# A change to a kernel

A Trainium2 kernel in raw Bass. Each change is traced through the code before it is run; then its result is given, and at the end why.

## The inputs

From the reference program:

~~~python
kernel_name = 'mk_adaln_d2_jaxref_r8_19e8a1'
~~~

The reference program's inputs, by name, type and shape:

~~~text
L0_attn_x: float32 [1, 2048, 128]
L0_attn_ln_w: float32 [4, 128]
L0_attn_ln_b: float32 [4, 128]
L0_attn_log_dt: float32 [4, 128]
L0_attn_A_re_log: float32 [4, 128, 32]
L0_attn_A_im: float32 [4, 128, 32]
L0_attn_C_re: float32 [4, 128, 32]
L0_attn_C_im: float32 [4, 128, 32]
L0_attn_D_skip: float32 [4, 128]
L0_attn_W_out: float32 [4, 256, 128]
L0_attn_b_out: float32 [4, 256]
L0_ffn_P_w: float32 [64, 128]
L0_ffn_U1: float32 [12, 64]
L0_ffn_U2: float32 [12, 64]
L0_ffn_U3: float32 [12, 64]
L0_ffn_W1: float32 [12, 512, 128]
L0_ffn_W2: float32 [12, 128, 512]
L0_ffn_b2: float32 [12, 128]
L0_c: float32 [1, 128]
L0_wmod: float32 [128, 768]
L1_attn_Wq: float32 [128, 128]
L1_attn_Wf: float32 [128, 128]
L1_attn_Wi: float32 [128, 128]
L1_attn_Wo: float32 [128, 128]
L1_ffn_wqkv: float32 [2, 128, 1536]
L1_ffn_q_scale: float32 [2, 64]
L1_ffn_k_scale: float32 [2, 64]
L1_ffn_wo: float32 [2, 512, 128]
L1_ffn_ln_g: float32 [2, 128]
L1_ffn_ln_b: float32 [2, 128]
L1_ffn_w1: float32 [2, 128, 682]
L1_ffn_b1: float32 [2, 682]
L1_ffn_w2: float32 [2, 341, 128]
L1_ffn_b2: float32 [2, 128]
L1_c: float32 [1, 128]
L1_wmod: float32 [128, 768]
~~~

## The kernel

This version passes the check below. Parts that the changes do not touch are left out, as marked.

~~~python
import math
from contextlib import ExitStack
import numpy as np
import concourse.bass as bass
from concourse import mybir
STAGE = "full"
F32 = mybir.dt.float32
F32R = mybir.dt.float32r
ALU = mybir.AluOpType
ACT = mybir.ActivationFunctionType
AX = mybir.AxisListType
P = 128
N_TOK = 2048
TILES = N_TOK // P
BLOCKS = N_TOK // 512
EPS_LN = 1e-5
S4_LAYERS = 4
MODES = 32
GROUPS = P // MODES
HG = P // GROUPS
CHUNK = 64
# ... lines 22 to 31 left out
PIECES = 4
# ... lines 33 to 38 left out
DEPTH, HEADS, HEAD_DIM, WINDOW = 2, 8, 64, 64
# ... lines 40 to 44 left out
def rotary_tables():
    half = np.arange(0, HEAD_DIM, 2, dtype=np.float32)
# ... lines 47 to 51 left out
    scale = base[None, :] ** power[:, None]
# ... lines 53 to 84 left out
def program(nc, dram, out, stage):
    ctx = ExitStack()
    with ctx:
        sems = {}
        def sem(name):
            if name not in sems:
                sems[name] = ctx.enter_context(nc.semaphore(name))
            return sems[name]
        KEPT, MAIN, ARENA = 4608, 32768, 53000
        kept = ctx.enter_context(nc.sbuf_tensor("kept", [P, KEPT], F32))
        with nc.sbuf_tensor("main", [P, MAIN], F32) as main:
# ... lines 96 to 106 left out
        bank = [ctx.enter_context(nc.psum_tensor(f"bank{i}", [P, 512], F32)) for i in range(8)]
# ... lines 108 to 120 left out
        def keep(*dims, parts=P):
            n = int(np.prod(dims))
            for start, end, tensor in stretches:
                if top[0] < end < top[0] + n:
                    top[0] = end
            at = top[0]
            top[0] += n
            return carve(at, *dims, parts=parts)
# ... lines 129 to 131 left out
        hT = keep(N_TOK)
        ident = keep(P)
# ... lines 134 to 136 left out
        mod = keep(12)
        one_plus = keep(12)
# ... lines 139 to 141 left out
        neg_half = keep(TILES)
        stats = keep(TILES, 6)
        mean_var = keep(TILES, 2)
# ... lines 145 to 151 stand in the diff
        tp = keep(P, CHUNK)
        wmod_sb = tp.rearrange("p a b -> p (a b)")[:, 0:2 * 768].rearrange("p (a b) -> p a b", a=2)
        back = keep(HG, 2, P, parts=CHUNK)
        pow_re = keep(HG, CHUNK)
        pow_im = keep(HG, CHUNK)
        k_re = keep(HG, CHUNK)
        k_im = keep(HG, CHUNK)
        b_re, b_im = (k_re.rearrange("p a b -> p (a b)")[:, i * HG * CHUNKS:(i + 1) * HG * CHUNKS].rearrange("p (h c) -> p h c", c=CHUNKS) for i in (0, 1))
        s_a, s_b = (k_im.rearrange("p a b -> p (a b)")[:, i * HG * CHUNKS:(i + 1) * HG * CHUNKS].rearrange("p (h c) -> p h c", c=CHUNKS) for i in (0, 1))
        z_tok = keep(TILES, P)
# ... lines 162 to 209 left out
        moe_norm = keep(TILES, P)
# ... lines 211 to 221 left out
        gla_norm = keep(TILES, P)
# ... lines 223 to 254 left out
        ff_norm = carve(at_heads, TILES, P)
# ... lines 256 to 275 left out
        LN_A, LN_B, LN_C, LN_D = 0, 1 + S4_LAYERS, 2 + S4_LAYERS, 3 + S4_LAYERS
        LN_S4, LN_FF = 1, 4 + S4_LAYERS
        def going_back(n):
            return n if isinstance(n, int) and n == LN_A else n - S4_LAYERS
        def ln_pe_tokens(pe, src, written=None, base=0):
            for b in range(BLOCKS):
                if written is not None:
                    pe.wait_ge(sem(written), base + b + 1)
                for t in range(4):
                    c = 4 * b + t
                    last = nc.tensor.transpose(bank[b][:, t * P:(t + 1) * P], src[:, c * P:(c + 1) * P], ident)
# ... lines 287 to 324 stand in the diff
                                     bias=bias, scale=scale).then_inc(sem(out_name), 1)
        CLOSE, FAR = slice(0, NEAR), slice(NEAR, N_EXP)
# ... lines 327 to 341 left out
        def s4_dve_powers(dve, chain, G):
# ... lines 343 to 382 left out
            V.tensor_tensor(c2_im, s5, s6, ALU.add).then_inc(sem("s4_coef"), 1)
            dve.wait_ge(sem("s4_coef"), G + 1)
            V.tensor_tensor(four(pow_re), hi(anc_re), lo(anc_re), ALU.mult)
            link(V.tensor_tensor(four(k_re), hi(anc_im), lo(anc_im), ALU.mult))
            V.tensor_tensor(pow_re, pow_re, k_re, ALU.subtract).then_inc(sem("s4_pow_re"), 1)
            dve.wait_ge(sem("s4_pow_re"), G + 1)
            V.tensor_tensor(k_re, pow_re, c2_re.unsqueeze(2).to_broadcast([P, HG, CHUNK]), ALU.mult).then_inc(sem("s4_k_re"), 1)
        def s4_dve_layer(dve, chain, L, more):
            V = nc.vector
            link = chain.link
            if more:
# ... lines 394 to 407 stand in the diff
                    last = V.scalar_tensor_tensor(zu[0:CHUNK, :, 2 * c + half], z_tok[r, c, :], rstd[r, c:c + 1],
                                                  ln_wb[r, 1, :], ALU.mult, ALU.add)
# ... lines 410 to 412 left out
            for k in range(PIECES):
                dve.wait_ge(sem("s4_in_ps"), L * PIECES + k + 1)
# ... lines 415 to 441 left out
            dve.wait_ge(sem("s4_y"), L * PIECES + PIECES)
            V.transpose(yT, glu_sig).then_inc(sem("s4_yT"), 1)
            for b in range(BLOCKS):
                dve.wait_ge(sem("s4_sig"), L * BLOCKS + b + 1)
                sl = slice(512 * b, 512 * b + 512)
                link(V.scalar_tensor_tensor(glu_sig[:, sl], bank[4 + 2 * (b % 2)][:, :], b_out[:, 0:1],
                                            glu_sig[:, sl], ALU.add, ALU.mult))
# ... lines 449 to 477 stand in the diff
                        last = T.matmul(bank[k][32 * g:32 * g + 32, 2 * MODES * (hh % PIECE):2 * MODES * (hh % PIECE + 1)],
                                        zu[0:CHUNK, HG * g + hh, :], back[:, hh, :, 32 * g:32 * g + 32], start=True, stop=True)
                last.then_inc(sem("s4_in_ps"), 1)
# ... lines 481 to 487 stand in the diff
                        last = T.matmul(bank[4 + k][32 * g:32 * g + 32, CHUNK * (hh % PIECE):CHUNK * (hh % PIECE + 1)],
                                        zu[:, HG * g + hh, :], tp[:, HG * g + hh, :], start=True, stop=True)
                last.then_inc(sem("s4_y_ps"), 1)
            pe.wait_ge(sem("s4_y_ps"), (L + 1) * PIECES)
            pe.sem_inc(sem("s4_tp_free"), 1)
            pe.wait_ge(sem("s4_yT"), L + 1)
            for b in range(BLOCKS):
                if b >= 2:
                    pe.wait_ge(sem("s4_h"), L * BLOCKS + b - 1)
# ... lines 497 to 500 left out
        def s4_act_magnitudes(act, G):
            A = nc.scalar
            act.wait_ge(sem("s4_prm_in"), G * 16 + 16)
            A.activation(exps, prm[:, 0:2, :], ACT.Exp).then_inc(sem("s4_exps"), 1)
# ... lines 505 to 507 left out
            A.activation(mag, mag, ACT.Exp).then_inc(sem("s4_mag"), 1)
        def s4_act_decay(act, G):
            nc.scalar.activation(r_chunk, dta[:, 0, :], ACT.Exp, scale=float(CHUNK)).then_inc(sem("s4_mag"), 1)
        def s4_act_sines(act, G, which, done):
            A = nc.scalar
            act.wait_ge(sem("s4_theta"), G + 1)
            A.activation(sn[:, :, which], theta[:, :, which], ACT.Sin)
            A.activation(turns[:, :, which], theta[:, :, which], ACT.Sin, scale=0.5).then_inc(sem(done), 1)
            act.wait_ge(sem(done), G * 3 + 1)
            A.activation(theta[:, :, which], turns[:, :, which], ACT.Square).then_inc(sem(done), 1)
            act.wait_ge(sem(done), G * 3 + 2)
            A.activation(cosn[:, :, which], theta[:, :, which], ACT.Copy, scale=-2.0, bias=1.0).then_inc(sem(done), 1)
        def s4_act_layer(act, L, more):
# ... lines 521 to 535 stand in the diff
            if more:
                s4_act_sines(act, L + 1, CLOSE, "s4_sin")
# ... lines 538 to 540 left out
            for k in range(PIECES):
                act.wait_ge(sem("s4_y_ps"), L * PIECES + k + 1)
                A.activation(y_act.rearrange("p i h -> p h i")[:, PIECE * k:PIECE * (k + 1), :],
                             bank[4 + k][:, :].rearrange("p (h i) -> p h i", i=CHUNK)[:, :, ::-1],
                             ACT.Gelu_apprx_tanh).then_inc(sem("s4_y"), 1)
            act.wait_ge(sem("s4_yT"), L + 1)
            for b in range(BLOCKS):
                act.wait_ge(sem("s4_glu_ps"), L * BLOCKS + b + 1)
                A.activation(glu_sig[:, 512 * b:512 * b + 512], bank[5 + 2 * (b % 2)][:, :],
                             ACT.Sigmoid, bias=b_out[:, 1:2]).then_inc(sem("s4_sig"), 1)
        def s4_pool_powers(pool, chain, G):
            G_ = nc.gpsimd
# ... lines 553 to 555 left out
            G_.tensor_tensor(pow_im, pow_im, k_im, ALU.add).then_inc(sem("s4_pow_im"), 1)
            pool.wait_ge(sem("s4_coef"), G + 1)
            pool.wait_ge(sem("s4_pow_im"), G + 1)
            G_.tensor_tensor(k_im, pow_im, small[9].unsqueeze(2).to_broadcast([P, HG, CHUNK]), ALU.mult).then_inc(sem("s4_k_im"), 1)
# ... lines 560 to 565 left out
            G_.tensor_tensor(g_re, phi_c, c2r, ALU.mult)
            G_.tensor_tensor(g_im, phi_c, c2i, ALU.mult)
            G_.tensor_tensor(g_x, phi_s, c2i, ALU.mult)
            chain.link(G_.tensor_tensor(g_y, phi_s, c2r, ALU.mult))
            G_.tensor_tensor(g_re, g_re, g_x, ALU.subtract)
            G_.tensor_tensor(g_im, g_im, g_y, ALU.add).then_inc(sem("s4_phases"), 1)
        def s4_pool_angles(pool, chain, G):
            G_ = nc.gpsimd
# ... lines 574 to 580 stand in the diff
            link(G_.tensor_scalar(turns, theta, 1.0 / (2 * math.pi), MAGIC, ALU.mult, ALU.add))
            G_.tensor_scalar(turns, turns, MAGIC, None, ALU.subtract).then_inc(sem("s4_turns"), 1)
# ... lines 583 to 586 left out
        def s4_sp_layer(sp, L, first, more):
            whole = (lambda x: x) if isinstance(L, int) else sp.snap
# ... lines 589 to 595 stand in the diff
                sp.dma_start(prm, dram["prm"][L + 1]).then_inc(sem("s4_prm_in"), 16)
            if not first:
                sp.wait_ge(sem("s4_h"), h)
                turn()
            for dst, name in ((skip, "skip"), (ln_wb, "ln_wb"), (w_out, "w_out"), (b_out, "b_out")):
                sp.dma_start(dst, dram[name][L]).then_inc(sem("s4_layer_in"), 16)
            for name in ("s4_tp_free", "s4_pow_re", "s4_pow_im"):
                sp.wait_ge(sem(name), one)
                turn()
# ... lines 605 to 608 left out
            sp.wait_ge(sem("s4_k_rows"), rows)
            turn()
            sp.dma_start(k_pad[:, 0:CHUNK].rearrange("(g h) m -> g h m", g=GROUPS), k_rows).then_inc(sem("s4_k_out"), 16)
            sp.wait_ge(sem("s4_k_out"), k_out)
            turn()
            for g in range(GROUPS):
                src = bass.AP(tensor=k_pad.tensor, offset=g * HG * 2 * CHUNK, ap=[[1, CHUNK], [2 * CHUNK, HG], [1, CHUNK]])
                sp.dma_start(tp[0:CHUNK, HG * g:HG * (g + 1), :], src).then_inc(sem("s4_toep_in"), 16)
            sp.wait_ge(sem("s4_u"), one)
            turn()
            for ri, src in ((0, u_re), (1, u_im)):
                for g in range(GROUPS):
                    at = CHUNK + MODES * ri
# ... lines 622 to 628 stand in the diff
            act.wait_ge(sem("moe_shifted"), 1)
            A.activation(weight, logit, ACT.Exp).then_inc(sem("moe_exp"), 1)
            act.wait_ge(sem("moe_w2_in"), 16)
            for e in range(EXPERTS):
                A.activation(w2_high_s[:, e], w2_low[:, e], ACT.Copy).then_inc(sem("moe_w2_high"), 1)
            def high(b, e):
                act.wait_ge(sem("moe_raw"), b * EXPERTS + e + 1)
                A.activation(x_high_s[:, e % AHEAD, :], x_low[:, e % AHEAD, :], ACT.Copy).then_inc(sem("moe_x_high"), 1)
            def block_of_tokens(b, more):
                for e in range(AHEAD, EXPERTS):
                    high(b, e)
                for m in range(HID_CHUNKS):
                    act.wait_ge(sem("moe_h"), b * HID_CHUNKS + m + 1)
                    A.activation(hid_low[:, m, :], bank[m][:, :], ACT.Gelu)
                    A.activation(hid_high_s[:, m, :], bank[m][:, :], ACT.Gelu).then_inc(sem("moe_hid_high"), 1)
# ... lines 644 to 651 left out
        def moe_dve(dve, link):
# ... lines 653 to 663 left out
            half = TILES // 2
# ... lines 665 to 677 left out
            link(V.tensor_scalar(room, room, -1.0, float(TOP), ALU.mult, ALU.add))
            link(V.tensor_tensor(g3(ranks), g3(ranks), room.unsqueeze(2).to_broadcast(wide), ALU.is_le))
            link(V.tensor_tensor(equal, equal, ranks, ALU.mult))
            link(V.tensor_tensor(above, above, equal, ALU.add))
            dve.wait_ge(sem("moe_exp"), 1)
            link(V.tensor_tensor(weight, weight, above, ALU.mult))
            link(V.tensor_reduce(total, g3(weight), AX.X, ALU.add))
            link(V.reciprocal(total, total))
            V.tensor_tensor(g3(weight), g3(weight), total.unsqueeze(2).to_broadcast(wide), ALU.mult).then_inc(sem("moe_weight"), 1)
# ... lines 687 to 693 stand in the diff
                dve.sem_inc(sem(name), n)
            def raw(b, e):
# ... lines 696 to 700 left out
                cols = slice(512 * b, 512 * b + 512) if isinstance(b, int) else bass.ts(b, 512)
                V.tensor_tensor(x_low[:, e % AHEAD, :], hT[:, cols], share1[:, e, :], ALU.mult).then_inc(sem("moe_raw"), 1)
# ... lines 703 to 706 left out
            def block_of_tokens(b, more):
# ... lines 708 to 712 left out
                dve.sem_inc(sem("moe_share_free1"), 1)
# ... lines 714 to 732 left out
                dve.sem_inc(sem("moe_share_free2"), 1)
# ... lines 734 to 737 left out
                V.scalar_tensor_tensor(xT[:, cols], y_acc, gate[:, 5:6], xT[:, cols],
                                       ALU.mult, ALU.add).then_inc(sem("moe_x"), 1)
# ... lines 740 to 749 left out
        def moe_pe(pe):
            T = nc.tensor
            pe.wait_ge(sem("x_s4"), BLOCKS)
            ln_pe_tokens(pe, xT)
# ... lines 754 to 760 stand in the diff
                pe.wait_ge(sem("moe_addr"), c // 4 + 1)
                last = T.matmul(bank[4 + c // half][:, 36 * (c % half):36 * (c % half) + 36],
                                addr[:, c * P:(c + 1) * P], u_sb, start=True, stop=True)
                if c % half == half - 1:
                    last.then_inc(sem("moe_logit_ps"), 1)
            pe.wait_ge(sem("moe_weight"), 1)
            for c in range(TILES):
                last = T.transpose(bank[c // 4][0:36, (c % 4) * P:(c % 4 + 1) * P], weight[:, c, :], ident)
# ... lines 769 to 776 left out
            with pe.Fori(0, BLOCKS) as b:
                for e in range(EXPERTS):
# ... lines 779 to 785 left out
                    if e == EXPERTS - 1:
                        pe.wait_ge(sem("moe_h"), b * HID_CHUNKS + HID_CHUNKS)
                        pe.sem_inc(sem("moe_x_used"), 1)
# ... lines 789 to 803 left out
                for e in range(2, EXPERTS):
                    pe.wait_ge(sem("moe_y_read"), b * EXPERTS + e + 1)
                    for m in range(HID_CHUNKS):
                        last = output(e, m)
# ... lines 808 to 814 stand in the diff
                    c, j = 2 * k + i // 2, i % 2
                    last = A.activation(soft[:, c, j, :], bank[k][:, i * P:(i + 1) * P], ACT.Exp,
                                        bias=neg_max[:, c, j:j + 1], accum_out=soft_sum[:, c, j:j + 1])
                last.then_inc(sem("gla_exp"), 1)
            for b in range(BLOCKS):
                act.wait_ge(sem("gla_T_ps"), 2 * b + 2)
                sl = slice(512 * b, 512 * b + 512)
                A.activation(keepT[:, sl], bank[2 * b % 8 + 1][:, :], ACT.Copy)
                A.activation(kT[:, sl], bank[2 * b % 8 + 1][:, :], ACT.Copy, scale=-1.0, bias=1.0).then_inc(sem("gla_k"), 1)
        def gla_dve(dve, link):
# ... lines 825 to 843 left out
            for v in range(LIN_DIM):
# ... lines 845 to 852 left out
                V.tensor_tensor_scan(state[i], keepT, kv[i], 0.0, ALU.mult, ALU.add).then_inc(sem("gla_state"), 1)
            for b in range(BLOCKS):
                dve.wait_ge(sem("gla_o_ps"), b + 1)
                sl = slice(512 * b, 512 * b + 512)
                V.scalar_tensor_tensor(xT[:, sl], bank[4 + b][:, :], gate[:, 8:9], xT[:, sl], ALU.mult, ALU.add).then_inc(sem("gla_x"), 1)
        def gla_pe(pe):
            T = nc.tensor
            pe.wait_ge(sem("moe_x"), BLOCKS + 1)
# ... lines 861 to 867 stand in the diff
                    last.then_inc(sem("gla_logit_ps"), 1)
            pe.wait_ge(sem("gla_exp"), 8)
            for b in range(BLOCKS):
                pe.wait_ge(sem("gla_soft"), 2 * b + 2)
                for j in range(2):
                    for t in range(4):
                        last = T.transpose(bank[2 * b + j][:, t * P:(t + 1) * P], soft[:, 4 * b + t, j, :], ident)
                    last.then_inc(sem("gla_T_ps"), 1)
            def values(v):
                for b in range(BLOCKS):
                    if v:
                        pe.wait_ge(sem("gla_kv"), BLOCKS * (v - 1) + b + 1)
                    T.matmul(bank[b][:, :], wi_sb[:, v, :], hT[:, 512 * b:512 * b + 512], start=True, stop=True).then_inc(sem("gla_v_ps"), 1)
# ... lines 881 to 893 left out
                    last.then_inc(sem("gla_read_used"), 1)
        PROJECTED = ((0, 1, 2), (3, 6, 7))
# ... lines 896 to 902 stand in the diff
                        q, k, v = PROJECTED[c % 2]
                        act.wait_ge(sem("ff_qk_ps"), L * TILES + c + 1)
                        if c >= 2:
                            act.wait_ge(sem("ff_norm2"), L * TILES + c - 1)
                        A.activation(squares[:, 2 * (c % 2)], bank[q][:, :], ACT.Square).then_inc(sem("ff_sq"), 1)
                        A.activation(squares[:, 2 * (c % 2) + 1], bank[k][:, :], ACT.Square).then_inc(sem("ff_sq"), 1)
                    if c:
                        act.wait_ge(sem("ff_norm2"), L * TILES + c)
                        A.activation(norms[:, c - 1], norms[:, c - 1], ACT.Sqrt).then_inc(sem("ff_norm"), 1)
                    if c < TILES:
# ... lines 913 to 915 left out
                        A.activation(v_tok[:, c, :], bank[v][:, :], ACT.Copy).then_inc(sem("ff_v"), 1)
                    if c:
                        for name, dst, bk in (("q", qhT, 4), ("k", khT, 5)):
                            act.wait_ge(sem(f"ff_{name}T_ps"), L * TILES + c)
                            A.activation(dst[:, :, (c - 1) * P:c * P], bank[bk][:, :].rearrange("p (j t) -> p j t", j=4),
                                         ACT.Copy).then_inc(sem(f"ff_{name}T"), 1)
                def exponentials(c):
                    act.wait_ge(sem("at_bias"), L * TILES + c + 1)
                    first = WINDOW if c == 0 else 0
                    for h in range(HEADS):
                        i = HEADS * (c % 2) + h
                        A.activation(scores[:, i, first:KEYS], scores[:, i, first:KEYS], ACT.Exp,
                                     scale=row_scale[:, c % 2, h:h + 1], bias=row_bias[:, c % 2, h:h + 1],
                                     accum_out=row_sum[:, c % 2, h:h + 1]).then_inc(sem("at_exp"), 1)
                exponentials(0)
                for c in range(TILES):
# ... lines 932 to 934 left out
                    A.activation(probsT[:, 4:8, :], bank[4][:, :].rearrange("p (a b) -> p a b", a=4), ACT.Copy).then_inc(sem("at_PT_act"), 1)
                    act.wait_ge(sem("at_o_ps"), L * TILES + c + 1)
                    if c % 4 == 0 and c:
# ... lines 938 to 943 stand in the diff
                                 scale=cols[:, 7:8]).then_inc(sem("ff_nT"), 1)
                n = len(FF_CHUNKS)
                for b in range(BLOCKS):
                    for i, (at, size) in enumerate(FF_CHUNKS):
# ... lines 948 to 951 left out
                        A.activation(ff_g[0:size, i, :], bank[FF_BANKS[i][1]][0:size, :], ACT.Gelu,
                                     bias=cols[0:size, 3 + i:4 + i]).then_inc(sem("ff_gelu"), 1)
        def ff_dve(dve, chain):
            V = nc.vector
# ... lines 956 to 962 stand in the diff
            def shift(name):
                V.memset(sT[HEAD_DIM:P, 0:1], 0.0)
                V.tensor_copy(sT[0:HEAD_DIM, :], hT[0:HEAD_DIM, :])
                V.tensor_copy(sT[HEAD_DIM:P, 1:N_TOK], hT[HEAD_DIM:P, 0:N_TOK - 1]).then_inc(sem(name), 1)
            with dve.Fori(0, DEPTH) as L:
                chain.body(L, FF_DVE_LINKS)
                shift("ff_s")
                dve.wait_ge(sem("ff_tables"), L + 1)
                for c in range(TILES + 1):
                    i = c % 2
                    for j, dst in ((0, q_rot), (1, k_rot)):
# ... lines 974 to 985 left out
                        if j == 1 and c:
                            dve.wait_ge(sem("ff_norm"), L * TILES + c)
# ... lines 988 to 994 left out
                dve.sem_inc(sem("ff_wqkv_free"), 1)
                def masked(c, ks):
                    i = c % 2
                    first = WINDOW if c == 0 else 0
                    if c >= 2:
                        dve.wait_ge(sem("at_P"), L * TILES + c - 1)
                    for k in ks:
# ... lines 1002 to 1004 left out
                        V.tensor_tensor(scores[:, h0:h0 + 3:2, first:KEYS], s2[:, :, first:KEYS],
                                        mask_sb[:, first:KEYS].unsqueeze(1).to_broadcast([P, 2, KEYS - first]),
                                        ALU.add).then_inc(sem("at_s"), 1)
                def maxima(c):
                    i = c % 2
                    first = WINDOW if c == 0 else 0
# ... lines 1011 to 1019 left out
                def attended(b):
                    dve.wait_ge(sem("at_wo_ps"), L * BLOCKS + b + 1)
                    sl = slice(512 * b, 512 * b + 512)
                    V.tensor_tensor(hT[:, sl], hT[:, sl], bank[5][:, :], ALU.add).then_inc(sem("at_h"), 1)
# ... lines 1024 to 1050 left out
                dve.sem_inc(sem("ff_tables_free"), 1)
# ... lines 1052 to 1054 left out
                def fed(b):
                    dve.wait_ge(sem("ff_y_ps"), L * BLOCKS + b + 1)
                    sl = slice(512 * b, 512 * b + 512)
                    V.scalar_tensor_tensor(hT[:, sl], bank[4 + b % 2][:, :], cols[:, 6:7], hT[:, sl], ALU.add, ALU.add).then_inc(sem("ff_x"), 1)
                for b in range(BLOCKS):
                    for i, (at, size) in enumerate(FF_CHUNKS):
                        k = n * b + i
                        dve.wait_ge(sem("ff_gelu"), L * n * BLOCKS + k + 1)
                        V.scalar_tensor_tensor(ff_h[0:size, n * (b % 2) + i, :], bank[FF_BANKS[i][0]][0:size, :], cols[0:size, i:i + 1],
                                               ff_g[0:size, i, :], ALU.add, ALU.mult).then_inc(sem("ff_act"), 1)
# ... lines 1065 to 1068 left out
                dve.sem_inc(sem("ff_w_free"), 1)
            chain.leave(DEPTH)
            for b in range(BLOCKS):
                sl = slice(512 * b, 512 * b + 512)
                V.scalar_tensor_tensor(xT[:, sl], hT[:, sl], gate[:, 11:12], xT[:, sl], ALU.mult, ALU.add).then_inc(sem("x_ff"), 1)
        def ff_pe(pe):
            T = nc.tensor
# ... lines 1076 to 1082 stand in the diff
                def project(c):
                    q, k, v = PROJECTED[c % 2]
# ... lines 1085 to 1105 left out
                def score(c, ks):
                    first = WINDOW if c == 0 else 0
# ... lines 1108 to 1192 left out
        def _(sp):
            sp.dma_start(ident, dram["ident"]).then_inc(sem("consts_in"), 16)
# ... lines 1195 to 1200 left out
            sp.dma_start(k_pad[:, CHUNK:2 * CHUNK], k_im[:, 0, :]).then_inc(sem("s4_zero_out"), 16)
# ... lines 1202 to 1206 left out
            if stage != "s4d":
                sp.wait_ge(sem("x_s4"), BLOCKS)
                for dst, name in ((pw_sb, "pw"), (u_sb, "u"), (b2_sb, "b2")):
                    sp.dma_start(dst, dram[name]).then_inc(sem("moe_consts_in"), 16)
# ... lines 1211 to 1214 left out
                sp.wait_ge(sem("moe_wT_out"), 16)
                with sp.Fori(0, BLOCKS) as b:
# ... lines 1217 to 1223 stand in the diff
                sp.wait_ge(sem("moe_x"), BLOCKS + 1)
                for dst, name in ((wqf_sb, "wqf"), (wi_sb, "wi"), (wo8_sb, "wo8")):
                    sp.dma_start(dst, dram[name]).then_inc(sem("gla_w_in"), 16)
            if stage == "full":
                sp.wait_ge(sem("gla_x"), BLOCKS)
                sp.dma_start(mask_sb, dram["mask"]).then_inc(sem("ff_consts_in"), 16)
# ... lines 1230 to 1243 stand in the diff
            sp.dma_start(out.rearrange("o (c i) d -> i (o c) d", i=P), ff_norm).then_inc(sem("stored"), 16)
            sp.wait_ge(sem("stored"), 16)
# ... lines 1246 to 1276 stand in the diff
                    if v >= 2:
# ... lines 1278 to 1284 stand in the diff
                    for i in range(4):
                        row = qk_rows[:, i, :].unsqueeze(1).to_broadcast([P, TILES, HEAD_DIM])
                        last = nc.gpsimd.tensor_tensor(scaled[:, i], scaled[:, i], row, ALU.mult)
                    last.then_inc(sem("ff_tables"), 1)
                    for c in range(TILES + 1):
# ... lines 1290 to 1295 left out
                        if c < TILES:
                            i = c % 2
                            pool.wait_ge(sem("ff_rot"), L * 2 * TILES + 2 * c + 1)
                            nc.gpsimd.tensor_tensor(q_rot[:, i], q_rot[:, i], rot_tmp[:, 2 * i], ALU.add).then_inc(sem("ff_q"), 1)
                            pool.wait_ge(sem("ff_rot"), L * 2 * TILES + 2 * c + 2)
                            chain.mark(nc.gpsimd.tensor_tensor(k_rot[:, i], k_rot[:, i], rot_tmp[:, 2 * i + 1], ALU.add))
                    for c in range(TILES):
# ... lines 1303 to 1305 left out
                        two = slice(HEADS * (c % 2), HEADS * (c % 2 + 1))
                        inv = lambda n: row_inv[:, c % 2].unsqueeze(2).to_broadcast([P, HEADS, n])
                        if c:
                            nc.gpsimd.tensor_tensor(probs_before.rearrange("p (h j) -> p h j", j=WINDOW)[:, two],
# ... lines 1310 to 1316 stand in the diff
            act.wait_ge(sem("consts_in"), 48)
            nc.scalar.activation(cond_sig, cond, ACT.Sigmoid).then_inc(sem("cond_sig"), 1)
            act.wait_ge(sem("mod_ready"), 1)
            s4_act_magnitudes(act, 0)
# ... lines 1321 to 1327 stand in the diff
            if stage != "s4d":
                moe_act(act)
# ... lines 1330 to 1333 left out
            for b in range(BLOCKS):
                act.wait_ge(sem("result_ps"), b + 1)
                nc.scalar.activation(ff_norm[:, 4 * b:4 * b + 4, :], bank[b][:, :].rearrange("p (a b) -> p a b", a=4), ACT.Copy).then_inc(sem("result"), 1)
        @block.vector
        def _(dve):
# ... lines 1339 to 1351 left out
            V.scalar_tensor_tensor(gate, mod_sign, -1.0, mod_abs, ALU.add, ALU.mult).then_inc(sem("mod_ready"), 1)
# ... lines 1353 to 1363 left out
            dve.wait_ge(sem("s4_h"), S4_LAYERS * BLOCKS)
            for b in range(BLOCKS):
                sl = slice(512 * b, 512 * b + 512)
                V.scalar_tensor_tensor(xT[:, sl], hT[:, sl], gate[:, 2:3], xT[:, sl], ALU.mult, ALU.add).then_inc(sem("x_s4"), 1)
# ... lines 1368 to 1375 left out
        def _(pe):
# ... lines 1377 to 1383 left out
            pe.sem_inc(sem("s4_tp_free"), 1)
# ... lines 1385 to 1473 left out
~~~

## The check

Each version is built for the chip and then run in the instruction-level simulator with its race detector on. The run must end, and the outputs must be finite and agree with the reference within bounds. A version can fail by a data race, a semaphore race, a deadlock, NaN or inf, wrong values, a read of memory that it has not written, or a refusal by the build. The simulator fills memory that was never written with NaN and refuses most reads of bytes that still belong to an earlier tile. The race detector takes semaphore waits and drains, with what follows from them, as order. Queue order serves between TensorE's matmuls and transposes, except in the row-tile case below; on another engine it does not order a compute instruction's write after an earlier compute instruction's read, whatever the distance. It also counts as data races, when nothing orders them, two engines on one PSUM bank and 32-partition quadrant, reads included; two matmuls from different row tiles of one tiling mode into one bank and quadrant; and two Pool instructions in which different Q7 cores both read or both write the same 16 partitions, the cores being counted from each operand's start partition. A wait on an engine's compute instruction covers its earlier compute instructions. Most reads of SBUF or PSUM bytes last written under another tensor's name are refused, padding included.

## Change 1, to the kernel above

~~~diff
--- before.py
+++ after.py
@@ -145,7 +145,10 @@
         rstd = keep(TILES)
         var_eps = keep(TILES)
         eps_col = keep(TILES)
-        turn_mark = keep(3)
+        neg_mean = keep(TILES // 2)
+        neg_one = keep(TILES // 2)
+        shift = keep(TILES // 2)
+        turn_mark = keep(4)
         pool_mark = keep(1)
         top[0] = phase_base = KEPT
         zu = keep(P, CHUNKS)
@@ -287,38 +290,55 @@
                 last.then_inc(sem("ln_tokens"), 1)
         def ln_pe_back(pe, n, normed):
             for b in range(BLOCKS):
-                pe.wait_ge(sem("ln_normed"), going_back(n) * BLOCKS + b + 1)
+                pe.wait_ge(sem("ln_normed" if b < 2 else "ln_normed_act"), going_back(n) * 2 + b % 2 + 1)
                 for t in range(4):
                     c = 4 * b + t
                     last = nc.tensor.transpose(bank[4 + b][:, t * P:(t + 1) * P], normed[:, c, :], ident)
                 last.then_inc(sem("ln_back"), 1)
         def ln_dve_stats(dve, n):
-            for b in range(BLOCKS):
-                dve.wait_ge(sem("ln_tokens"), n * BLOCKS + b + 1)
-                for t in range(4):
-                    c = 4 * b + t
-                    nc.vector.bn_stats(stats[:, c, :], bank[b][:, t * P:(t + 1) * P]).then_inc(sem("ln_stats"), 1)
-            dve.wait_ge(sem("ln_stats"), n * TILES + TILES)
-            nc.vector.memset(turn_mark[:, 0:1], 0.0)
-            for c in range(TILES):
-                nc.vector.bn_aggr(mean_var[:, c, :], stats[:, c, :]).then_inc(sem("ln_aggr"), 1)
+            for half in range(2):
+                for b in (2 * half, 2 * half + 1):
+                    dve.wait_ge(sem("ln_tokens"), n * BLOCKS + b + 1)
+                    for t in range(4):
+                        c = 4 * b + t
+                        nc.vector.bn_stats(stats[:, c, :], bank[b][:, t * P:(t + 1) * P]).then_inc(sem("ln_stats"), 1)
+                dve.wait_ge(sem("ln_stats"), n * TILES + 8 * (half + 1))
+                nc.vector.memset(turn_mark[:, half:half + 1], 0.0)
+                for c in range(8 * half, 8 * half + 8):
+                    nc.vector.bn_aggr(mean_var[:, c, :], stats[:, c, :]).then_inc(sem("ln_aggr"), 1)
         def ln_dve(dve, n, normed):
             ln_dve_stats(dve, n)
-            dve.wait_ge(sem("ln_rstd"), n + 1)
-            for b in range(BLOCKS):
+            dve.wait_ge(sem("ln_rstd"), n * 2 + 1)
+            for b in range(2):
                 for t in range(4):
                     c = 4 * b + t
                     last = nc.vector.tensor_scalar(normed[:, c, :], bank[b][:, t * P:(t + 1) * P],
                                                    mean_var[:, c, 0:1], rstd[:, c:c + 1],
                                                    ALU.subtract, ALU.mult)
-                    if t == 3:
-                        last.then_inc(sem("ln_normed"), 1)
-        def ln_pool(pool, n):
-            pool.wait_ge(sem("ln_aggr"), n * TILES + TILES)
-            nc.gpsimd.tensor_tensor(var_eps, mean_var[:, :, 1], eps_col, ALU.add).then_inc(sem("ln_eps"), 1)
-            pool.wait_ge(sem("ln_eps"), n + 1)
-            nc.gpsimd.tensor_tensor(rstd, var_eps, neg_half, ALU.pow).then_inc(sem("ln_rstd"), 1)
-        def ln_act(act, n, out_name, dst, scale, bias):
+                last.then_inc(sem("ln_normed"), 1)
+        def ln_pool(pool, n, shared):
+            G_ = nc.gpsimd
+            for half in range(2):
+                tiles = slice(8 * half, 8 * half + 8)
+                pool.wait_ge(sem("ln_aggr"), n * TILES + 8 * (half + 1))
+                G_.tensor_tensor(var_eps[:, tiles], mean_var[:, tiles, 1], eps_col[:, tiles], ALU.add).then_inc(sem("ln_eps"), 1)
+                if half and shared:
+                    G_.tensor_tensor(neg_mean, mean_var[:, tiles, 0], neg_one, ALU.mult)
+                pool.wait_ge(sem("ln_eps"), n * 2 + half + 1)
+                G_.tensor_tensor(rstd[:, tiles], var_eps[:, tiles], neg_half[:, tiles], ALU.pow).then_inc(sem("ln_rstd"), 1)
+            if shared:
+                pool.wait_ge(sem("ln_rstd"), n * 2 + 2)
+                G_.tensor_tensor(shift, neg_mean, rstd[:, tiles], ALU.mult).then_inc(sem("ln_shift"), 1)
+        def ln_act_normalise(act, n, normed):
+            act.wait_ge(sem("ln_shift"), going_back(n) + 1)
+            for b in (2, 3):
+                for t in range(4):
+                    c = 4 * b + t
+                    last = nc.scalar.activation(normed[:, c, :], bank[b][:, t * P:(t + 1) * P], ACT.Identity,
+                                                bias=shift[:, c - 8:c - 7], scale=rstd[:, c:c + 1])
+                last.then_inc(sem("ln_normed_act"), 1)
+        def ln_act(act, n, normed, out_name, dst, scale, bias):
+            ln_act_normalise(act, n, normed)
             for b in range(BLOCKS):
                 act.wait_ge(sem("ln_back"), going_back(n) * BLOCKS + b + 1)
                 nc.scalar.activation(dst[:, 512 * b:512 * b + 512], bank[4 + b][:, :], ACT.Identity,
@@ -394,14 +414,14 @@
                 s4_dve_angles(dve, L + 1)
             ln_dve_stats(dve, LN_S4 + L)
             dve.wait_ge(sem("s4_layer_in"), L * 64 + 64)
-            V.memset(turn_mark[:, 1:2], 0.0)
+            V.memset(turn_mark[:, 2:3], 0.0)
             dve.wait_ge(sem("ln_aggr"), (LN_S4 + L + 1) * TILES)
             for c in range(TILES):
                 last = V.scalar_tensor_tensor(z_tok[:, c, :], bank[c // 4][:, (c % 4) * P:(c % 4 + 1) * P], mean_var[:, c, 0:1],
                                               ln_wb[:, 0, :], ALU.subtract, ALU.mult)
             link(last)
-            dve.wait_ge(sem("ln_rstd"), LN_S4 + L + 1)
-            V.memset(turn_mark[:, 2:3], 0.0)
+            dve.wait_ge(sem("ln_rstd"), (LN_S4 + L) * 2 + 2)
+            V.memset(turn_mark[:, 3:4], 0.0)
             for c in range(TILES):
                 for half in range(2):
                     r = slice(CHUNK * half, CHUNK * half + CHUNK)
@@ -449,29 +469,30 @@
                 V.tensor_tensor(hT[:, sl], hT[:, sl], glu_sig[:, sl], ALU.add).then_inc(sem("s4_h"), 1)
         def s4_pe_layer(pe, L, first):
             T = nc.tensor
-            ln_pe_tokens(pe, hT, "lnA_out" if first else "s4_h", 0 if first else (L - 1) * BLOCKS)
-            pe.wait_ge(sem("s4_pow_re"), L + 1)
-            pe.wait_ge(sem("s4_pow_im"), L + 1)
-            pe.sem_inc(sem("pe_turn"), 1)
-            for q in range(HG // 2):
-                if q >= 4:
-                    pe.wait_ge(sem("s4_back"), L * (HG // 2) + q - 3)
-                    pe.sem_inc(sem("pe_turn"), 1)
-                for i in range(4):
-                    last = T.transpose(bank[4 + q % 4][0:CHUNK, i * P:(i + 1) * P], (pow_re, pow_im)[i % 2][:, 2 * q + i // 2, :], ident)
-                last.then_inc(sem("s4_back_ps"), 1)
+            ln_pe_tokens(pe, hT, "ln_out" if first else "s4_h", 0 if first else (L - 1) * BLOCKS)
             pe.wait_ge(sem("s4_k_re"), L + 1)
             pe.wait_ge(sem("s4_k_im"), L + 1)
             for k in range(PIECES):
-                pe.wait_ge(sem("s4_back"), L * (HG // 2) + HG // 2 - 3 + k)
                 T.matmul(bank[4 + k][0:GROUPS, :], sel[:, 0, :], k_re[:, PIECE * k:PIECE * (k + 1), :], start=True, stop=False)
                 T.matmul(bank[4 + k][0:GROUPS, :], sel[:, 1, :], k_im[:, PIECE * k:PIECE * (k + 1), :], start=False, stop=True).then_inc(sem("s4_k_ps"), 1)
             pe.wait_ge(sem("s4_k_rows"), L * (PIECES + 1) + 1)
             pe.wait_ge(sem("s4_layer_in"), L * 64 + 64)
             T.matmul(bank[4][0:GROUPS, 0:HG], sel[:, 0, :], small[8], start=True, stop=False)
             T.matmul(bank[4][0:GROUPS, 0:HG], ident[0:GROUPS, 0:GROUPS], skip, start=False, stop=True).then_inc(sem("s4_k_ps"), 1)
+            pe.wait_ge(sem("s4_pow_re"), L + 1)
+            pe.wait_ge(sem("s4_pow_im"), L + 1)
+            pe.sem_inc(sem("turn"), 1)
+            for q in range(HG // 2):
+                if q >= 4:
+                    pe.wait_ge(sem("s4_back"), L * (HG // 2) + q - 3)
+                else:
+                    pe.wait_ge(sem("s4_k_rows"), L * (PIECES + 1) + (q + 1 if q else PIECES + 1))
+                pe.sem_inc(sem("turn"), 1)
+                for i in range(4):
+                    last = T.transpose(bank[4 + q % 4][0:CHUNK, i * P:(i + 1) * P], (pow_re, pow_im)[i % 2][:, 2 * q + i // 2, :], ident)
+                last.then_inc(sem("s4_back_ps"), 1)
             pe.wait_ge(sem("s4_z"), L + 1)
-            pe.sem_inc(sem("pe_turn"), 1)
+            pe.sem_inc(sem("turn"), 1)
             for k in range(PIECES):
                 for hh in range(PIECE * k, PIECE * (k + 1)):
                     for g in range(GROUPS):
@@ -481,7 +502,7 @@
             pe.wait_ge(sem("s4_toep_in"), L * 16 * PIECES + 16 * PIECES)
             pe.wait_ge(sem("s4_pow_moved"), L * 128 + 128)
             pe.wait_ge(sem("s4_u_moved"), L * 128 + 128)
-            pe.wait_ge(sem("s4_k_rows"), (L + 1) * (PIECES + 1))
+            pe.wait_ge(sem("s4_back"), (L + 1) * (HG // 2))
             for k in range(PIECES):
                 for hh in range(PIECE * k, PIECE * (k + 1)):
                     for g in range(GROUPS):
@@ -521,15 +542,15 @@
             A = nc.scalar
             if more:
                 s4_act_magnitudes(act, L + 1)
-            for q in range(HG // 2):
-                act.wait_ge(sem("s4_back_ps"), L * (HG // 2) + q + 1)
-                A.activation(back[:, 2 * q:2 * q + 2], bank[4 + q % 4][0:CHUNK, :].rearrange("p (a b c) -> p a b c", a=2, b=2), ACT.Copy).then_inc(sem("s4_back"), 1)
             for k in range(PIECES):
                 act.wait_ge(sem("s4_k_ps"), L * (PIECES + 1) + k + 1)
                 src = bank[4 + k][0:GROUPS, :].rearrange("p (a b) -> p a b", a=PIECE)
                 A.activation(k_rows[:, PIECE * k:PIECE * (k + 1), 0:CHUNK - 1], src[:, :, 1:CHUNK], ACT.Copy).then_inc(sem("s4_k_rows"), 1)
             act.wait_ge(sem("s4_k_ps"), (L + 1) * (PIECES + 1))
             A.activation(k_rows[:, :, CHUNK - 1], bank[4][0:GROUPS, 0:HG], ACT.Copy).then_inc(sem("s4_k_rows"), 1)
+            for q in range(HG // 2):
+                act.wait_ge(sem("s4_back_ps"), L * (HG // 2) + q + 1)
+                A.activation(back[:, 2 * q:2 * q + 2], bank[4 + q % 4][0:CHUNK, :].rearrange("p (a b c) -> p a b c", a=2, b=2), ACT.Copy).then_inc(sem("s4_back"), 1)
             if more:
                 act.wait_ge(sem("s4_phases"), L + 1)
                 s4_act_decay(act, L + 1)
@@ -574,7 +595,7 @@
             wide = [P, HG, N_EXP]
             def link(instruction):
                 chain.link(instruction)
-                pool.sem_inc(sem("pool_turn"), 1)
+                pool.sem_inc(sem("turn"), 1)
             pool.wait_ge(sem("s4_dta"), G + 1)
             link(G_.tensor_tensor(theta, dta[:, 1, :].unsqueeze(2).to_broadcast(wide),
                                   expo.unsqueeze(1).to_broadcast(wide), ALU.mult))
@@ -589,7 +610,7 @@
             one, rows, k_out = whole(L + 1), whole((L + 1) * (PIECES + 1)), whole(L * 16 + 16)
             toep_in, h = whole(L * 16 * PIECES), L if first else whole(L * BLOCKS)
             def turn():
-                sp.sem_inc(sem("sp_turn"), 1)
+                sp.sem_inc(sem("turn"), 1)
             if more:
                 sp.wait_ge(sem("s4_coef"), one)
                 turn()
@@ -622,7 +643,7 @@
                     sp.dma_start(zu[at:at + MODES, HG * g:HG * (g + 1), :], src[32 * g:32 * g + 32]).then_inc(sem("s4_u_moved"), 16)
         def moe_act(act):
             A = nc.scalar
-            ln_act(act, LN_B, "lnB_out", hT, one_plus[:, 4:5], mod[:, 3:4])
+            ln_act(act, LN_B, moe_norm, "ln_out", hT, one_plus[:, 4:5], mod[:, 3:4])
             act.wait_ge(sem("moe_w1_in"), 16)
             for e in range(EXPERTS):
                 A.activation(w1_high_s[:, e, :], w1_low[:, e, :], ACT.Copy).then_inc(sem("moe_w1_high"), 1)
@@ -687,7 +708,7 @@
             for b in range(BLOCKS):
                 dve.wait_ge(sem("moe_wT_ps"), b + 1)
                 V.tensor_copy(weightT[:, 512 * b:512 * b + 512], bank[b][0:36, :]).then_inc(sem("moe_wT"), 1)
-            dve.wait_ge(sem("lnB_out"), BLOCKS)
+            dve.wait_ge(sem("ln_out"), 2 * BLOCKS)
         def moe_dve_blocks(dve, chain):
             V = nc.vector
             for name, n in (("moe_share_free1", 1), ("moe_share_free2", 1), ("moe_y_read", 2), ("moe_x", 1)):
@@ -754,7 +775,7 @@
             ln_pe_back(pe, LN_B, moe_norm)
             pe.wait_ge(sem("moe_consts_in"), 48)
             for b in range(BLOCKS):
-                pe.wait_ge(sem("lnB_out"), b + 1)
+                pe.wait_ge(sem("ln_out"), BLOCKS + b + 1)
                 T.matmul(bank[b][0:ADDR, :], pw_sb, hT[:, 512 * b:512 * b + 512], start=True, stop=True).then_inc(sem("moe_addr_ps"), 1)
             half = TILES // 2
             for c in range(TILES):
@@ -808,7 +829,7 @@
                     last.then_inc(sem("moe_y_ps"), 1)
         def gla_act(act):
             A = nc.scalar
-            ln_act(act, LN_C, "lnC_out", hT, one_plus[:, 7:8], mod[:, 6:7])
+            ln_act(act, LN_C, gla_norm, "ln_out", hT, one_plus[:, 7:8], mod[:, 6:7])
             for k in range(8):
                 act.wait_ge(sem("gla_max"), k + 1)
                 for i in range(4):
@@ -861,7 +882,7 @@
             ln_pe_tokens(pe, xT)
             ln_pe_back(pe, LN_C, gla_norm)
             pe.wait_ge(sem("gla_w_in"), 48)
-            pe.wait_ge(sem("lnC_out"), BLOCKS)
+            pe.wait_ge(sem("ln_out"), 3 * BLOCKS)
             for c in range(TILES):
                 last = T.matmul(bank[c // 2][:, 256 * (c % 2):256 * (c % 2) + 256], hT[:, c * P:(c + 1) * P], wqf_sb, start=True, stop=True)
                 if c % 2:
@@ -896,7 +917,7 @@
         FF_BANKS = ((0, 1), (2, 3), (6, 7))
         def ff_act(act):
             A = nc.scalar
-            ln_act(act, LN_D, "lnD_out", hT, one_plus[:, 10:11], mod[:, 9:10])
+            ln_act(act, LN_D, ff_norm, "ln_out", hT, one_plus[:, 10:11], mod[:, 9:10])
             with act.Fori(0, DEPTH) as L:
                 for c in range(TILES + 1):
                     if c < TILES:
@@ -938,6 +959,7 @@
                         act.wait_ge(sem("at_wo_ps"), L * BLOCKS + c // 4)
                     A.activation(oT[0:HEAD_DIM, :, (c % 4) * P:(c % 4 + 1) * P], bank[6][0:HEAD_DIM, :].rearrange("p (j t) -> p j t", j=4),
                                  ACT.Copy).then_inc(sem("at_o_even"), 1)
+                ln_act_normalise(act, LN_FF + L, ff_norm)
                 for b in range(BLOCKS):
                     act.wait_ge(sem("ln_back"), (LN_FF - S4_LAYERS) * BLOCKS + L * BLOCKS + b + 1)
                     A.activation(nT[:, 512 * b:512 * b + 512], bank[4 + b][:, :], ACT.Identity, bias=cols[:, 8:9],
@@ -956,7 +978,7 @@
             link = chain.link
             ln_dve(dve, LN_D, ff_norm)
             dve.wait_ge(sem("ff_consts_in"), 16)
-            dve.wait_ge(sem("lnD_out"), BLOCKS)
+            dve.wait_ge(sem("ln_out"), 4 * BLOCKS)
             dve.sem_inc(sem("ff_wqkv_free"), 1)
             dve.sem_inc(sem("ff_w_free"), 1)
             dve.sem_inc(sem("ff_tables_free"), 1)
@@ -1076,7 +1098,7 @@
             pe.wait_ge(sem("gla_x"), BLOCKS)
             ln_pe_tokens(pe, xT)
             ln_pe_back(pe, LN_D, ff_norm)
-            pe.wait_ge(sem("lnD_out"), BLOCKS)
+            pe.wait_ge(sem("ln_out"), 4 * BLOCKS)
             with pe.Fori(0, DEPTH) as L:
                 pe.wait_ge(sem("ff_s"), L + 1)
                 pe.wait_ge(sem("ff_wqkv_in"), L * 48 + 48)
@@ -1217,7 +1239,7 @@
                     free = sp.snap(b + 1)
                     for r, (dst, name) in enumerate(((share1, "1"), (share2, "2"))):
                         sp.wait_ge(sem("moe_share_free" + name), free)
-                        sp.sem_inc(sem("sp_turn"), 1)
+                        sp.sem_inc(sem("turn"), 1)
                         rows = share_d[(r + 1) * EXPERTS:(r + 2) * EXPERTS, bass.ts(b, 512)]
                         sp.dma_start(dst, rows.partition_broadcast(P)).then_inc(sem("moe_share_in" + name), 16)
             if stage not in ("s4d", "moe"):
@@ -1230,14 +1252,14 @@
                 with sp.Fori(0, DEPTH) as L:
                     one = sp.snap(L + 1)
                     sp.wait_ge(sem("ff_wqkv_free"), one)
-                    sp.sem_inc(sem("sp_turn"), 1)
+                    sp.sem_inc(sem("turn"), 1)
                     sp.dma_start(wqkv_sb, dram["wqkv"][L]).then_inc(sem("ff_wqkv_in"), 16)
                     sp.dma_start(qk_rows, dram["qk_rows"][L]).then_inc(sem("ff_wqkv_in"), 16)
                     sp.wait_ge(sem("ff_tables_free"), one)
-                    sp.sem_inc(sem("sp_turn"), 1)
+                    sp.sem_inc(sem("turn"), 1)
                     sp.dma_start(scaled, dram["tables"]).then_inc(sem("ff_wqkv_in"), 16)
                     sp.wait_ge(sem("ff_w_free"), one)
-                    sp.sem_inc(sem("sp_turn"), 1)
+                    sp.sem_inc(sem("turn"), 1)
                     for dst, name in ((wo_sb, "wo"), (wf1_sb, "wf1"), (wf2_sb, "wf2"), (cols, "cols")):
                         sp.dma_start(dst, dram[name][L]).then_inc(sem("ff_w_in"), 16)
             sp.wait_ge(sem("result"), BLOCKS)
@@ -1246,31 +1268,32 @@
         @block.gpsimd
         def _(pool):
             nc.gpsimd.memset(eps_col, EPS_LN)
+            nc.gpsimd.memset(neg_one, -1.0)
             nc.gpsimd.memset(ones, 1.0)
             nc.gpsimd.memset(neg_half, -0.5).then_inc(sem("p_set"), 1)
             pool.wait_ge(sem("p_set"), 1)
-            ln_pool(pool, LN_A)
+            ln_pool(pool, LN_A, shared=True)
             chain = Chain(pool, sem("p_chain"))
             pool.wait_ge(sem("s4_consts_in"), 32)
             s4_pool_angles(pool, chain, 0)
             s4_pool_powers(pool, chain, 0)
             with pool.Fori(0, S4_LAYERS - 1) as L:
                 chain.body(L, 4)
-                ln_pool(pool, LN_S4 + L)
+                ln_pool(pool, LN_S4 + L, shared=False)
                 s4_pool_angles(pool, chain, L + 1)
                 pool.wait_ge(sem("s4_pow_moved"), L * 128 + 128)
                 pool.wait_ge(sem("s4_u"), L + 1)
                 s4_pool_powers(pool, chain, L + 1)
             chain.leave(S4_LAYERS - 1)
-            ln_pool(pool, LN_S4 + S4_LAYERS - 1)
+            ln_pool(pool, LN_S4 + S4_LAYERS - 1, shared=False)
             if stage != "s4d":
-                ln_pool(pool, LN_B)
+                ln_pool(pool, LN_B, shared=True)
                 for w_high_s, w_low, w_low_s, n in ((w1_high_s, w1_low, w1_low_s, "1"), (w2_high_s, w2_low, w2_low_s, "2")):
                     for e in range(EXPERTS):
                         pool.wait_ge(sem(f"moe_w{n}_high"), e + 1)
                         nc.gpsimd.tensor_tensor(w_low_s[:, e], w_low[:, e], w_high_s[:, e], ALU.subtract).then_inc(sem(f"moe_w{n}_low"), 1)
             if stage not in ("s4d", "moe"):
-                ln_pool(pool, LN_C)
+                ln_pool(pool, LN_C, shared=True)
                 for v in range(LIN_DIM):
                     i = v % 2
                     pool.wait_ge(sem("gla_state"), v + 1)
@@ -1278,7 +1301,7 @@
                         pool.wait_ge(sem("gla_read_used"), v - 1)
                     nc.gpsimd.tensor_tensor(read[i], state[i], qT, ALU.mult).then_inc(sem("gla_read"), 1)
             if stage == "full":
-                ln_pool(pool, LN_D)
+                ln_pool(pool, LN_D, shared=True)
                 with pool.Fori(0, DEPTH) as L:
                     chain.body(L, TILES)
                     pool.wait_ge(sem("ff_wqkv_in"), L * 48 + 48)
@@ -1310,7 +1333,7 @@
                                                     scores[:, two, 0:WINDOW], inv(WINDOW), ALU.mult)
                         nc.gpsimd.tensor_tensor(probs_own[:, two], scores[:, two, WINDOW:KEYS], inv(P),
                                                 ALU.mult).then_inc(sem("at_P"), 1)
-                    ln_pool(pool, LN_FF + L)
+                    ln_pool(pool, LN_FF + L, shared=True)
                 chain.leave(DEPTH)
         @block.scalar
         def _(act):
@@ -1321,7 +1344,7 @@
             s4_act_decay(act, 0)
             s4_act_sines(act, 0, CLOSE, "s4_sin")
             s4_act_sines(act, 0, FAR, "s4_sin_far")
-            ln_act(act, LN_A, "lnA_out", hT, one_plus[:, 1:2], mod[:, 0:1])
+            ln_act(act, LN_A, z_tok, "ln_out", hT, one_plus[:, 1:2], mod[:, 0:1])
             with act.Fori(0, S4_LAYERS - 1) as L:
                 s4_act_layer(act, L, more=True)
             s4_act_layer(act, S4_LAYERS - 1, more=False)
~~~

### Trace

1. Hunks in order.
- Storage: adds `neg_mean`, `neg_one`, `shift` (8 columns each), and `turn_mark` goes from 3 to 4.
- LN helpers: statistics and rstd run in two halves. ACT normalises blocks 2 and 3 under `ln_shift` and `ln_normed_act`; `ln_rstd` and `ln_eps` now count 2 per LN.
- `s4_dve_layer`: marks move to columns 2 and 3, and the wait becomes `ln_rstd` at 2n+2.
- `s4_pe_layer`: the k matmuls go before the `pow` transposes, and the waits on `s4_back` and `s4_k_rows` change.
- `s4_act_layer`: `k_rows` copies go before the `back` copies.
- `turn` replaces three marker semaphores.
- `ln_out` replaces the four `lnX_out`.
- FF loop: gains `ln_act_normalise`.
- Pool: gains the `neg_one` memset and a `shared` argument.

2. Storage. The growth is 3·8+1 = 25 fp32 columns. Several `keep` lines of the kept region are left out, so the total against `KEPT = 4608` cannot be formed. Who writes the new bytes first? `neg_one` is set before the `neg_half` memset that raises `p_set`, and `pool.wait_ge(sem("p_set"), 1)` covers it. `neg_mean` is written before the second `pow`, and `pool.wait_ge(sem("ln_rstd"), n * 2 + 2)` covers it. `shift` is read by ACT only after `ln_shift`.

3. Counts of the LN semaphores. Pool raises `ln_rstd` to 2n+1 and then 2n+2. LN_A (n=0): DVE waits for 1, which is tiles 0..7, exactly the tiles it normalises. S4 with L=0 (n=1): DVE waits for 4, both halves. `ln_shift` rises only for shared LNs: A gives 1, B (n=5, going_back 1) waits for 2, C for 3, D for 4, and LN_FF+L (8+L-4) for 5+L. `ln_normed` and `ln_normed_act` rise by 2 per shared LN, and PE waits for going_back·2 + b%2 + 1. All agree.

4. Is there a bank conflict in the shared normalisation? DVE reads banks 0 and 1 while ACT reads banks 2 and 3. DVE's `bn_stats` on banks 2 and 3 precede `ln_aggr` at 16, which Pool awaits before `ln_shift`. PE's backs write banks 4..7. The banks are disjoint. ACT's operands are a PSUM input with [P,1] SBUF scale and bias pointers, which ScalarE takes.

5. Later reuse of `rstd`, `shift` and `mean_var`: ACT's last read feeds `ln_normed_act`, PE waits on it in `ln_pe_back`, and the next LN's tokens come later on PE. The chain from tokens to `bn_aggr` to Pool therefore orders the next writes. For ACT's write of `ff_norm` over `at_heads`, `ln_shift` follows work of PE, DVE and Pool in the same chain.

6. `turn`: several engines increment it. No printed line waits on it, so no wait can be met by the wrong increment. `ln_out` reaches 4, 8, 12, 16 from ACT alone; waits at `BLOCKS + b + 1`, `2 * BLOCKS`, `3 * BLOCKS` and `4 * BLOCKS` match those stages.

7. `s4_pe_layer`, banks 4..7 on entry. For L=0, `ln_pe_tokens` waited for `ln_out` 1..4, so ACT has read banks 4..7. For L=1 it waited for `s4_h` up to 4, after DVE and ACT read the glu banks. The k matmuls may write.

8. Order within banks 4..7. Bank 4's second use waits for `s4_k_rows` L·5+1. Transposes: q=0 waits for L·5+5 (bank 4, fifth copy), q=1 for L·5+2 (bank 5), q=2 for +3, q=3 for +4; q=4 waits for `s4_back` L·16+1, and q=15 for L·16+12. ACT issues `k_rows` before `back` in the same order, so no cycle appears. The y matmuls wait for `s4_back` (L+1)·16, so banks 4..7 are free there too.

9. Which waits left with the removed lines? The old k loop had `pe.wait_ge(sem("s4_back"), L * (HG // 2) + HG // 2 - 3 + k)`. With HG = 32, k=3 gives L·16+16: every `back` copy done. That stood before the input matmuls, whose operand is `back[:, hh, :, 32 * g:32 * g + 32]`. What guards this read now?

10. Between the transposes and that read stand only `pe.wait_ge(sem("s4_z"), L + 1)` and a `turn` increment. The strongest earlier wait is q=15's, L·16+12. Copy q writes `back[:, 2 * q:2 * q + 2]`, so 12 copies cover hh 0..23. The input loop at k=0..2 reads hh 0..23, covered. At k=3 it reads hh 24..31, written by copies q=12..15, which PE has not awaited. The full wait `(L + 1) * (HG // 2)` comes only after all the input matmuls.

11. Could `s4_z` imply those copies? DVE's printed work ahead of `zu` waits on `ln_tokens`, `ln_stats`, `s4_layer_in`, `ln_aggr` and `ln_rstd`; none follows ACT's `back` copies of this layer. Lines 410 to 412 are left out, and nothing in the printed z computation uses `back`. PE's own order does not help, since the copy is on ACT and itself waits for `s4_back_ps` from the transposes immediately before.

12. In layer 0, copies 13..16 and matmuls hh 24..31 touch the same 64 partitions with no edge. If timing were unlucky the bytes would be unwritten in layer 0 and stale in later layers; if lucky, values would be right and the accesses still unordered.

13. Remaining: `pow_re` and `pow_im` are now read later by PE, but Pool's next powers wait for `s4_u`, which follows the input results and so the transposes. `b_re` over `k_re` comes after `s4_in_ps`, behind the k matmuls.

14. Weighing: the counts and banks close, and no cycle was found. The unordered ACT write and PE read of `back` for hh 24..31 is present on every schedule in each S4 layer, and a detector that takes only waits and drains, with what follows from them, as order between engines should report it first. NaN or wrong values would need a particular timing. The forecast is a data race.

Verdict before the run: it fails with a data race (chance of passing: 5 in 100).

### Result

The version failed with a data race.

~~~text
RaceCondition: Single-core race (core 0)
READ(main) without proper synchronization with prior op WRITE(main) which is Activation instruction #46, but this READ is only synchronized with Activation instructions through #45.
Prior Instruction I-1052 : ACT Activation wait:S[s4_back_ps]>=R[Activation_tmp_1049] out=[dt.float32@main_set+18432:[[32768, 64], [1, 512]]] in=[dt.float32@bank4_set:[[512, 64], [1, 512]], 0, 1, 0] func=ActivationFunctionType.Copy  update:S[s4_back]++1
Current Instruction I-4847 :  PE Matmult out=[dt.float32@bank3_set:[[512, 32], [1, 64]]] in=[dt.float32@main_set+18432:[[32768, 64], [128, 2], [1, 32]], dt.float32@main_set+768:[[32768, 64], [1, 32]]] start_tensor_calc=True stop_tensor_calc=True tile_size=(64, 32) tile_position=(0, 0) 
~~~

## Trying a fix

Step 10 found this. Both `main_set+18432` operands start at hh 24, group 0: the write is copy q=12 (#46), the read the `bank3` matmul at k=3. PE's wait L·16+12 ends at #45. All sixteen copies must be awaited before the input loop.

~~~diff
--- before.py
+++ after.py
@@ -493,4 +493,5 @@
                 last.then_inc(sem("s4_back_ps"), 1)
             pe.wait_ge(sem("s4_z"), L + 1)
+            pe.wait_ge(sem("s4_back"), (L + 1) * (HG // 2))
             pe.sem_inc(sem("turn"), 1)
             for k in range(PIECES):
~~~

The sixteenth `s4_back` increment of the layer covers every earlier ACT copy, so all reads of `back` become ordered. ACT needs only the k matmuls and transposes already issued, so no cycle arises. The later identical wait stays, redundant. The risk is a second fault that the first report hid, in the halved normalisation, the shared `turn` or the FF stage; the traced counts there close. Chance of passing: 83 in 100.

The patched version passed the check.

The pass confirms that the missing order on `back` was the fault; the patched version was not run on a chip. The patch cures it, but the cause's "All sixteen copies must be awaited before the input loop" is too strong: only k=3 reads what copies q=12 to 15 write, so a wait there would do. What is given up is the overlap of k=0 to 2 with those copies. The other hunks were not tested alone.

## Why change 1 failed

The deciding rule is the check's: only waits, drains and what follows from them give order between engines. The wait that change 1 removed from the k loop was written to free banks 4 to 7, yet it also protected the input matmuls' operand, because those matmuls came after it on PE. The Trainium skill's overview calls unsynced concurrent access to the same memory a real hazard, so the output on a chip could be wrong too.

The trace in hindsight. The forecast before the run was right, by the reported cause. Steps 9 and 10 decided it; recounted, these hold.

Step 13 is incomplete. It closes both `pow_re` and `pow_im` with "Pool's next powers wait for `s4_u`", but `pow_re` is written by DVE (`V.tensor_tensor(pow_re, pow_re, k_re, ALU.subtract)`), so Pool's wait does not by itself cover it. The DVE call for the next layer is in left-out lines, as are the writes to `b_re`; step 13 rested on those. Step 11 also had left-out lines between, which the message now settles.

The patched version passed, so the check found no second fault in what steps 2 to 8 went through.

To carry over. When stages on one engine are reordered and a wait is moved or removed, list every later read and write it covered, and check that the waits still ahead of each, with what follows from them, reach the last access that must come before it: here 12 copies awaited against 16 read.
